# A change to a kernel

A Trainium2 kernel in raw Bass. Each change is traced through the code before it is run; then its result is given, and at the end why.

## The inputs

The reference program's inputs, by name, type and shape:

~~~text
x: float32 [8, 256, 256]
ctx_512: float32 [8, 64, 64]
L0_xattn_Wq: float32 [2048, 256]
L0_xattn_w_kc_q: float32 [16, 128, 192]
L0_xattn_w_kc_kv: float32 [16, 128, 64]
L0_xattn_W_qr: float32 [16, 192, 64]
L0_xattn_W_kr: float32 [16, 64, 64]
L0_xattn_Wo: float32 [256, 2048]
L0_ffn_w_gate_up: float32 [2048, 256]
L0_ffn_w_proj: float32 [256, 1024]
L1_xattn_Wq: float32 [2048, 256]
L1_xattn_w_kc_q: float32 [16, 128, 192]
L1_xattn_w_kc_kv: float32 [16, 128, 64]
L1_xattn_W_qr: float32 [16, 192, 64]
L1_xattn_W_kr: float32 [16, 64, 64]
L1_xattn_Wo: float32 [256, 2048]
L1_ffn_gate_w: float32 [8, 256]
L1_ffn_w1: float32 [8, 256, 176]
L1_ffn_w3: float32 [8, 256, 176]
L1_ffn_w2: float32 [8, 176, 256]
L1_ffn_sw1: float32 [256, 352]
L1_ffn_sw3: float32 [256, 352]
L1_ffn_sw2: float32 [352, 256]
L2_xattn_Wq: float32 [256, 256]
L2_xattn_Wkv_expand: float32 [512, 64]
L2_xattn_Wout: float32 [256, 256]
L2_ffn_Wg: float32 [704, 256]
L2_ffn_Wu: float32 [704, 256]
L2_ffn_Wd: float32 [256, 704]
L2_ffn_Wr: float32 [8, 256]
L2_ffn_Ag: float32 [8, 16, 256]
L2_ffn_Bg: float32 [8, 704, 16]
L2_ffn_Au: float32 [8, 16, 256]
L2_ffn_Bu: float32 [8, 704, 16]
L2_ffn_Ad: float32 [8, 16, 704]
L2_ffn_Bd: float32 [8, 256, 16]
L3_xattn_Wq: float32 [256, 256]
L3_xattn_Wkv_expand: float32 [512, 64]
L3_xattn_Wout: float32 [256, 256]
L3_ffn_gate_w: float32 [256, 8]
L3_ffn_gate_b: float32 [8]
L3_ffn_w1: float32 [8, 256, 1024]
L3_ffn_b1: float32 [8, 1024]
L3_ffn_w2: float32 [8, 1024, 256]
L3_ffn_b2: float32 [8, 256]
~~~

## The kernel

This version passes the check below. Parts that the changes do not touch are left out, as marked.

~~~python
from contextlib import ExitStack
import concourse.bass as bass
from concourse import mybir
F32 = mybir.dt.float32
BF16 = mybir.dt.bfloat16
ALU = mybir.AluOpType
ACT = mybir.ActivationFunctionType
AX = mybir.AxisListType
LAYERS = 8
P = 128
NB = 8
SQ = 256
D = 256
KC = D // P
NT = NB * SQ // P
# ... lines 16 to 20 left out
CQ = 192
HALF = CQ // 2
EPS_LN = 1e-5
EPS_RMS = 1.1920929e-07
E = 8
# ... lines 26 to 31 stand in the diff
    return bass.ds(i, n)
def credit(eng, sem, n):
    eng.sem_inc(sem, n)
def pairs_of_steps(eng, first, step, last, count=NB):
    first(0, 0)
# ... lines 37 to 41 left out
def norm_tables(c, name):
# ... lines 43 to 47 left out
    with nc.Block() as block:
        @block.vector
        def _(dve):
            done = [0]
            def link(ins):
                done[0] += 1
                ins.then_inc(n_chain, 1)
                dve.wait_ge(n_chain, done[0])
# ... lines 56 to 61 left out
            mean, rstd, t0, t1 = c.mean, c.rstd, c.tmp0, c.tmp1
# ... lines 63 to 69 left out
            nc.vector.tensor_scalar(t1[:], t0[:], EPS_LN, None, ALU.add).then_inc(n_var, 1)
# ... lines 71 to 73 left out
        def _(act):
            act.wait_ge(n_var, 1)
            nc.scalar.activation(c.tmp0[:], c.tmp1[:], ACT.Sqrt).then_inc(n_std, 1)
class Attention:
    def __init__(self, c, ctx, name, fills, scale, causal):
# ... lines 79 to 81 left out
        sb = lambda n, s, d=F32: ctx.enter_context(nc.sbuf_tensor(f"{name}_{n}", s, d))
        self.sb = sb
        sem = lambda n: c.sem(f"{name}_{n}")
        self.SC = ctx.enter_context(nc.psum_tensor(f"{name}_scores", [P, 2, H * L], F32))
        self.STG = ctx.enter_context(nc.psum_tensor(f"{name}_staging", [P, 2, 512], F32))
        self.TR = ctx.enter_context(nc.psum_tensor(f"{name}_tail", [P, 2, 512], F32))
        self.xn = sb("xn", [P, 2, 2, D])
        self.xT = sb("xT", [P, KC, SQ])
        self.kv = sb("kv", [P, 2, P])
        self.S = sb("S", [P, 2, H * L])
# ... lines 92 to 95 left out
        self.normed = sem("normed")
# ... lines 97 to 110 left out
        self.added = sem("added")
# ... lines 112 to 211 left out
                def first(b, p):
                    self.head_pe(pe, b, p)
                    self.scores_pe(pe, b, p)
                def step(b, p):
                    self.head_pe(pe, b + 1, 1 - p)
                    self.scores_pe(pe, b + 1, 1 - p)
                    self.tail_pe(pe, b, p)
# ... lines 219 to 221 left out
                def first(b, p):
                    self.head_act(act, b, p)
                    self.scores_act(act, b, p)
                def step(b, p):
                    self.head_act(act, b + 1, 1 - p)
                    self.softmax_act(act, b, p)
                    self.scores_act(act, b + 1, 1 - p)
                    self.tail_act(act, b, p)
                def last(b, p):
                    self.softmax_act(act, b, p)
                    self.tail_act(act, b, p)
# ... lines 233 to 237 left out
                def first(b, p):
                    self.head_dve(dve, b, p)
                    self.scores_dve(dve, b, p)
                def step(b, p):
                    self.head_dve(dve, b + 1, 1 - p)
                    self.softmax_dve(dve, b, p)
                    self.scores_dve(dve, b + 1, 1 - p)
                    self.tail_dve(dve, b, p)
                def last(b, p):
                    self.softmax_dve(dve, b, p)
                    self.tail_dve(dve, b, p)
# ... lines 249 to 271 left out
class Attention0(LatentAttention):
# ... lines 273 to 307 left out
    def fold(self, raw_dram):
        nc, c = self.nc, self.c
        with ExitStack() as ctx:
# ... lines 311 to 317 left out
            PZ, PY, PF = self.STG[:, 0, :], self.STG[:, 1, :], self.TR[:, 0, :]
# ... lines 319 to 390 left out
        nc, n_ch = self.nc, self.NCH
        pe.wait_ge(self.evacuated, 9 * b + 1)
        for ch in range(n_ch):
# ... lines 394 to 429 left out
        for ch in range(self.NCH):
# ... lines 431 to 496 left out
                def _(dve):
                    dve.wait_ge(q_loaded, 32)
                    for j in range(NPAIR):
                        dve.wait_ge(g_ready, j + 1)
                        nc.vector.tensor_tensor(
                            self.G[:, j], self.SC[:, j % 2, 0:512].rearrange("p (c a n) -> p c a n", c=2, a=2),
                            mask[:, j % 2, :, None, :].to_broadcast([P, 2, 2, P]), ALU.mult).then_inc(g_masked, 1)
# ... lines 504 to 516 left out
class HeadAttention(Attention):
    def __init__(self, c, ctx, name):
        super().__init__(c, ctx, name, fills=2, scale=0.25, causal=True)
        self.W = self.sb("weights", [P, 1536])
# ... lines 521 to 528 left out
        self.w_loaded = c.sem(f"{name}_w_loaded")
# ... lines 530 to 532 left out
            def _(sp):
                sp.dma_start(self.W[:], w).then_inc(self.w_loaded, 16)
                sp.dma_start(self.mask[:], mask).then_inc(self.w_loaded, 16)
                sp.wait_ge(self.w_loaded, 32)
# ... lines 537 to 587 left out
                ins = nc.tensor.matmul(self.TR[:, 0, t * D:(t + 1) * D], self.OT[:, g, t * P:(t + 1) * P], wo[:, g, :],
                                       start=(g == 0), stop=(g == 1))
        ins.then_inc(self.out_ready, 1)
    def values_act(self, act, b, p):
# ... lines 592 to 599 stand in the diff
        PX = ctx.enter_context(nc.psum_tensor(f"{name}_px", [P, 2, 512], F32))
        with nc.Block() as block:
            @block.vector
            def _(dve):
                with dve.Fori(0, NB // 2) as i:
# ... lines 605 to 615 stand in the diff
                with pe.Fori(0, NB // 2) as i:
                    for p in range(2):
                        b = 2 * i + p
                        pe.wait_ge(normed, 2 * b + 2)
# ... lines 620 to 626 left out
            def _(act):
                credit(act, copied, 2)
                with act.Fori(0, NB // 2) as i:
                    for p in range(2):
                        b = 2 * i + p
                        act.wait_ge(filled, 2 + b + 1)
                        nc.scalar.activation(XT[:, :, ds(b * SQ, SQ)], PX[:, p, :].rearrange("p (k s) -> p k s", k=KC),
                                             ACT.Copy).then_inc(copied, 1)
def gated(c, ctx, name, XT, W1, W3, W2, n_ch, comb=None, rms=False):
    nc = c.nc
    sb = lambda n, s: ctx.enter_context(nc.sbuf_tensor(f"{name}_{n}", s, F32))
    ps = lambda n, s: ctx.enter_context(nc.psum_tensor(f"{name}_{n}", s, F32))
    S1, HS = sb("silu", [P, 2, TB]), sb("hidden", [P, 2, TB])
    PG, PU, PY = ps("gate", [P, 2, TB]), ps("up", [P, 2, TB]), ps("out", [P, TPB, D])
    gate_ready, up_ready = c.sem(f"{name}_gate_ready"), c.sem(f"{name}_up_ready")
    silu_done, h_done, down_done = c.sem(f"{name}_silu_done"), c.sem(f"{name}_h_done"), c.sem(f"{name}_down_done")
    added = c.sem(f"{name}_added")
    if comb:
        sel, combT = comb
        PC, HG = ps("weight", [P, 2, TB]), sb("gated", [P, 2, TB])
        hg_done = c.sem(f"{name}_hg_done")
    if rms:
        SQH, ones = sb("squares", [P, 2, TB]), sb("ones", [P, 2])
        PS = ps("sum_squares", [P, TPB])
# ... lines 651 to 752 left out
            def _(pool):
                with pool.Fori(0, NBLK) as b:
                    for ch in range(n_ch):
                        n, p = n_ch * b + ch, ch % 2
                        pool.wait_ge(h_done, n + 1)
                        if ch >= 2:
                            pool.wait_ge(down_done, n - 1)
                        nc.gpsimd.tensor_tensor(SQH[:, p, :], HS[:, p, :], HS[:, p, :], ALU.mult).then_inc(sq_done, 1)
def ternary_ffn(c, d):
    nc = c.nc
    NW, F = 6144, 1024
    NG = NW // 64
    with ExitStack() as ctx:
        XT = ctx.enter_context(nc.sbuf_tensor("f0_xT", [P, KC, NB * SQ], F32))
        WGU = ctx.enter_context(nc.sbuf_tensor("f0_wgu", [P, KC, 2 * F], F32))
        WP = ctx.enter_context(nc.sbuf_tensor("f0_wp", [P, F // P, D], F32))
        loaded, chain = c.sem("f0_loaded"), c.sem("f0_quant_chain")
        filled, copied = c.sem("f0_w_filled"), c.sem("f0_w_copied")
        with ExitStack() as q:
# ... lines 772 to 780 left out
            with nc.Block() as block:
                @block.sync
                def _(sp):
                    sp.dma_start(raw[:].rearrange("p g n -> p (g n)"), d["f0_w"]).then_inc(loaded, 16)
                @block.vector
                def _(dve):
                    done = [0]
                    def link(ins):
                        done[0] += 1
                        ins.then_inc(chain, 1)
                        dve.wait_ge(chain, done[0])
# ... lines 792 to 808 left out
                def _(pe):
                    wf = w[:].rearrange("p g n -> p (g n)")
                    pe.wait_ge(chain, n_steps)
                    for f in range(6):
                        if f >= 2:
                            pe.wait_ge(copied, f - 1)
                        for i in range(8):
                            if f < 4:
                                at = (4 * f + i % 4) * D + (i // 4) * P
                            else:
                                at = 16 * D + (i % 2) * F + (4 * (f - 4) + i // 2) * P
# ... lines 820 to 822 left out
                def _(act):
                    for f in range(6):
                        act.wait_ge(filled, f + 1)
                        if f < 4:
                            nc.scalar.activation(WGU[:, :, 512 * f:512 * (f + 1)],
                                                 PW[:, f % 2, :].rearrange("p (k n) -> p k n", k=KC), ACT.Copy
                                                 ).then_inc(copied, 1)
                        else:
                            nc.scalar.activation(WP[:, 4 * (f - 4):4 * (f - 3), :],
                                                 PW[:, f % 2, :].rearrange("p (j n) -> p j n", j=4), ACT.Copy
# ... lines 833 to 844 stand in the diff
    ready, exped = c.sem(f"{name}_logits"), c.sem(f"{name}_route_exp")
# ... lines 846 to 852 stand in the diff
        PT = pctx.enter_context(nc.psum_tensor(f"{name}_pcomb", [P, 2, 512], F32))
        with nc.Block() as block:
            @block.tensor
            def _(pe):
                for t in range(NT):
# ... lines 858 to 861 left out
                if transposed:
                    pe.wait_ge(combined, 4 if by_slot else 1)
# ... lines 864 to 871 left out
            def _(act):
                act.wait_ge(shifted, 1)
                nc.scalar.activation(Pr[:], Pr[:], ACT.Exp).then_inc(exped, 1)
                if transposed:
                    for f in range(NT // 4):
                        act.wait_ge(ct_filled, f + 1)
                        nc.scalar.activation(combT[:, 512 * f:512 * (f + 1)], PT[0:width, f % 2, :], ACT.Copy
                                             ).then_inc(ct_copied, 1)
            @block.vector
            def _(dve):
                done = [0]
                def link(ins):
                    done[0] += 1
                    ins.then_inc(chain, 1)
                    dve.wait_ge(chain, done[0])
                wide = lambda a: a[:, :, None].to_broadcast(S3)
                order = c.order[:, None, :].to_broadcast(S3)
                v = nc.vector
                dve.wait_ge(ready, 1)
                src = PL[:]
                if bias is not None:
                    link(v.tensor_tensor(Pr[:], PL[:], bias[:, None, :].to_broadcast(S3), ALU.add))
                    src = Pr[:]
                link(v.tensor_reduce(m[:], src, AX.X, ALU.max))
                v.tensor_tensor(Pr[:], src, wide(m), ALU.subtract).then_inc(shifted, 1)
# ... lines 897 to 900 left out
                def pick(out, values):
# ... lines 902 to 904 left out
                    link(v.tensor_reduce(m[:], out[:], AX.X, ALU.max))
                    link(v.tensor_tensor(out[:], out[:], wide(m), ALU.is_equal))
                pick(sel1, Pr)
                link(v.scalar_tensor_tensor(t0[:], sel1[:], -2.0, Pr[:], ALU.mult, ALU.add))
                pick(t1, t0)
# ... lines 910 to 915 stand in the diff
                link(v.tensor_tensor(sel1[:], sel1[:], t1[:], ALU.add))
                link(v.tensor_tensor(sel1[:], sel1[:], Pr[:], ALU.mult))
                if renorm:
                    link(v.tensor_reduce(m[:], sel1[:], AX.X, ALU.add))
# ... lines 920 to 923 left out
                v.memset(comb[:, :, E:E + 1], 1.0).then_inc(combined, 1)
    return comb, combT
def moe_gated_ffn(c, d):
    nc = c.nc
    n_ch = 14
    with ExitStack() as ctx:
        sb = lambda n, s: ctx.enter_context(nc.sbuf_tensor(f"f1_{n}", s, F32))
        XT = sb("xT", [P, KC, NB * SQ])
        W1, W3, W2 = sb("w1", [P, KC, n_ch * P]), sb("w3", [P, KC, n_ch * P]), sb("w2", [P, n_ch, D])
        gate, sel = sb("router", [P, KC, E]), sb("sel", [E + 1, n_ch * P])
        loaded = c.sem("f1_loaded")
        with nc.Block() as block:
            @block.sync
            def _(sp):
                sp.dma_start(gate[:], d["f1_gate"]).then_inc(loaded, 16)
                sp.dma_start(sel[:], d["f1_sel"]).then_inc(loaded, 16)
                sp.dma_start(W1[:], d["f1_w1"]).then_inc(loaded, 16)
                sp.dma_start(W3[:], d["f1_w3"]).then_inc(loaded, 16)
                sp.dma_start(W2[:], d["f1_w2"]).then_inc(loaded, 16)
                sp.wait_ge(loaded, 80)
        transpose_x(c, "f1", XT)
        comb, combT = route(c, ctx, "f1", XT, gate, renorm=True, transposed=True)
        gated(c, ctx, "f1", XT, W1, W3, W2, n_ch, comb=(sel, combT))
def lora_ffn(c, d):
    nc = c.nc
    n_ch, R, SLOTS = 6, 16, 2
    F = n_ch * P
    with ExitStack() as ctx:
        sb = lambda n, s: ctx.enter_context(nc.sbuf_tensor(f"f2_{n}", s, F32))
        XT = sb("xT", [P, KC, NB * SQ])
        WG, WU, WD = sb("wg", [P, KC, F]), sb("wu", [P, KC, F]), sb("wd", [P, n_ch, D])
        gate = sb("router", [P, KC, E])
# ... lines 956 to 963 left out
            def _(sp):
                for t, n in ((gate, "gate"), (BB, "b"), (spread, "spread"), (AA, "a"), (WG, "wg"), (WU, "wu"),
                             (WD, "wd"), (AD, "ad"), (BD2, "bd")):
                    sp.dma_start(t[:], d[f"f2_{n}"]).then_inc(loaded, 16)
                sp.wait_ge(loaded, 144)
        transpose_x(c, "f2", XT)
        _, combT = route(c, ctx, "f2", XT, gate, renorm=False, transposed=True, by_slot=True)
# ... lines 971 to 977 left out
        ps = lambda n, s: ctx.enter_context(nc.psum_tensor(f"f2_{n}", s, F32))
        PG, PU, PY, PA = ps("gate_p", [P, 2, TB]), ps("up_p", [P, 2, TB]), ps("out", [P, TPB, D]), ps(
            "down_a", [P, SLOTS, TB])
        sem = lambda n: c.sem(f"f2_{n}")
        low_ready, low_copied, low_masked = sem("low_ready"), sem("low_copied"), sem("low_masked")
        w_ready, w_copied = sem("weights_ready"), sem("weights_copied")
# ... lines 984 to 987 left out
        ta_scaled, ta_summed, y_ready, added = sem("ta_scaled"), sem("ta_summed"), sem("y_ready"), sem("added")
# ... lines 989 to 1021 left out
            def _(dve):
                for b in range(NBLK):
                    for i in range(2):
                        dve.wait_ge(low_copied, 2 * b + i + 1)
                        for slot, mask in ((0, PG), (1, PU)):
                            dve.wait_ge(low_ready, 2 * b + slot + 1)
                            nc.vector.tensor_tensor(TM[:, slot, i, b * TB:(b + 1) * TB], LOW[:, i, :], mask[:, 1, :],
                                                    ALU.mult).then_inc(low_masked, 1)
        def bank(ch, slot=None):
            return (3 * ch + (0 if slot is None else 1 + slot)) % 2
        with nc.Block() as block:
# ... lines 1033 to 1103 left out
            def _(dve):
                credit(dve, added, 1)
                with dve.Fori(0, NBLK) as b:
# ... lines 1107 to 1128 left out
                    nc.vector.tensor_tensor(TA[:, 0, :], TA[:, 0, :], TA[:, 1, :], ALU.add).then_inc(ta_summed, 1)
                    dve.wait_ge(y_ready, b + 1)
                    for t in range(TPB):
                        x = c.X[:, ds(TPB * b + t, 1), :].rearrange("p a d -> p (a d)")
                        nc.vector.tensor_tensor(x, PY[:, t, :], x, ALU.add).then_inc(added, 1)
                    dve.wait_ge(added, 1 + TPB * b + TPB)
# ... lines 1135 to 1139 left out
            def _(pool):
                with pool.Fori(0, NBLK) as b:
                    for ch in range(n_ch):
# ... lines 1143 to 1147 left out
                        for e in range(SLOTS):
                            n = NE * b + 2 * ch + e
                            pool.wait_ge(es_done, n + 1)
                            pool.wait_ge(eu_done, n + 1)
                            if ch:
# ... lines 1153 to 1270 stand in the diff
        rot = ctx.enter_context(nc.sbuf_tensor("rot", [P, NB, L], F32))
        trig = ctx.enter_context(nc.sbuf_tensor("trig", [P, 2, L], F32))
        m_sem, a_sem, s_sem = c.sem("rope_products"), c.sem("rope_sum"), c.sem("bd_zero")
        with nc.Block() as block:
            @block.sync
            def _(sp):
                sp.dma_start(c.ident[:], d["ident"]).then_inc(c.loads, 16)
# ... lines 1278 to 1281 left out
                sp.dma_start(c.order[:], d["order"]).then_inc(c.loads, 16)
                sp.dma_start(c.X[:], d["x"].rearrange("b (t p) d -> p (b t) d", p=P)).then_inc(c.x_loaded, 16)
# ... lines 1284 to 1302 left out
        def _(pool):
            for s in c.handles:
                pool.sem_clear(s)
# ... lines 1306 to 1308 left out
def store(c, out):
    nc = c.nc
    stored = c.sem("stored")
    with nc.Block() as block:
        @block.sync
        def _(sp):
            sp.dma_start(out.rearrange("b (t p) d -> p (b t) d", p=P), c.X[:]).then_inc(stored, 16)
            sp.wait_ge(stored, 16)
def program(nc, d, out, layers):
    with ExitStack() as ctx:
# ... lines 1319 to 1322 left out
        def sem(name):
            c.handles.append(nc.alloc_semaphore(name=name))
            return c.handles[-1]
        c.sem = sem
        sb = lambda n, s, t=F32: ctx.enter_context(nc.sbuf_tensor(n, s, t))
        c.X = sb("X", [P, NT, D])
        c.ident = sb("ident", [P, P])
# ... lines 1330 to 1333 left out
        c.stats = sb("stats", [P, NT, 6])
        c.mean, c.rstd = sb("mean", [P, NT]), sb("rstd", [P, NT])
        c.tmp0, c.tmp1 = sb("tmp0", [P, NT]), sb("tmp1", [P, NT])
        c.order = sb("order", [P, E])
        c.n_norm = [0]
        c.wait_loads = lambda eng: eng.wait_ge(c.loads, 96)
# ... lines 1340 to 1367 left out
        if layers >= 7:
            norm_tables(c, "n6")
            with ExitStack() as a:
                att = HeadAttention(c, a, "a3")
                att.load(d["a3_w"], d["head_mask"])
# ... lines 1373 to 1380 stand in the diff
    d = {"x": g("x")}
    def rows(*parts):
        parts = [p.reshape(p.shape[0], -1) for p in parts]
        o = np.zeros((P, sum(p.shape[1] for p in parts)), np.float32)
        at = 0
        for p in parts:
            o[:p.shape[0], at:at + p.shape[1]] = p
            at += p.shape[1]
        return o
# ... lines 1390 to 1434 left out
    def by_k(w):
        return w.reshape(KC, P, -1).transpose(1, 0, 2)
    n1 = 14 * P
    pad = lambda w: np.concatenate([w, np.zeros((w.shape[0], n1 - w.shape[1]), np.float32)], 1)
    flat = lambda w: w.transpose(1, 0, 2).reshape(D, -1)
# ... lines 1440 to 1442 left out
    w2 = pad(np.concatenate([g("L1_ffn_w2").reshape(-1, D), g("L1_ffn_sw2")], 0).T)
# ... lines 1444 to 1446 left out
    d["order"] = np.tile(np.arange(E, 0, -1, dtype=np.float32), (P, 1))
# ... lines 1448 to 1464 left out
    spread = np.zeros((4, E, 4, E, 16), np.float32)
    for q in range(4):
        spread[q, np.arange(E), q, np.arange(E)] = 1.0
    d["f2_spread"] = spread.reshape(4 * E, 4, P)
# ... lines 1469 to 1476 stand in the diff
    import concourse.bacc as bacc
    from concourse.bass_utils import run_bass_kernel_spmd
    nc = bacc.Bacc("TRN2", target_bir_lowering=False, num_devices=1)
# ... lines 1480 to 1488 left out
~~~

## The check

Each version is built for the chip and then run in the instruction-level simulator with its race detector on. The run must end, and the outputs must be finite and agree with the reference within bounds. A version can fail by a data race, a semaphore race, a deadlock, NaN or inf, wrong values, a read of memory that it has not written, or a refusal by the build. The simulator fills memory that was never written with NaN and refuses most reads of bytes that still belong to an earlier tile.

## Change 1, to the kernel above

~~~diff
--- before.py
+++ after.py
@@ -26,6 +26,9 @@
 TB = 512
 NBLK = NB * SQ // TB
 TPB = TB // P
+CHOICES = 2
+NG = CHOICES * NT + E - 1
+I32, U32 = mybir.dt.int32, mybir.dt.uint32
 class Chip:
     pass
 def ds(i, n):
@@ -592,8 +595,9 @@
         act.wait_ge(self.o_ready, b + 1)
         self.nc.scalar.activation(self.OT[:].rearrange("p g s -> p (g s)"), self.TR[:, 1, :], ACT.Copy
                                   ).then_inc(self.o_copied, 1)
-def transpose_x(c, name, XT):
+def transpose_x(c, name, XT, rows=None):
     nc = c.nc
+    stored = [c.sem(f"{name}_rows_stored{p}") for p in range(2)] if rows is not None else []
     normed, filled, copied = c.sem(f"{name}_normed"), c.sem(f"{name}_xt_filled"), c.sem(f"{name}_xt_copied")
     with ExitStack() as ctx:
         xn = ctx.enter_context(nc.sbuf_tensor(f"{name}_xn", [P, 2, 2, D], F32))
@@ -605,11 +609,26 @@
                     for p in range(2):
                         b = 2 * i + p
                         dve.wait_ge(filled, 2 + b - 1)
+                        if rows is not None:
+                            dve.wait_ge(stored[p], 16 * i + 16)
                         for t in range(2):
                             nc.vector.tensor_scalar(
                                 xn[:, p, t, :], c.X[:, ds(2 * b + t, 1), :].rearrange("p a d -> p (a d)"),
                                 c.mean[:, ds(2 * b + t, 1)], c.rstd[:, ds(2 * b + t, 1)],
                                 ALU.subtract, ALU.mult).then_inc(normed, 1)
+            if rows is not None:
+                @block.sync
+                def _(sp):
+                    for p in range(2):
+                        credit(sp, stored[p], 16)
+                    with sp.Fori(0, NB // 2) as i:
+                        for p in range(2):
+                            b = 2 * i + p
+                            sp.wait_ge(normed, 2 * b + 2)
+                            sp.dma_start(rows[ds(b * SQ, SQ), :].rearrange("(t p) d -> p t d", p=P), xn[:, p]
+                                         ).then_inc(stored[p], 16)
+                    for p in range(2):
+                        sp.wait_ge(stored[p], 16 * (NB // 2) + 16)
             @block.tensor
             def _(pe):
                 credit(pe, filled, 2)
@@ -833,12 +852,13 @@
                                                  ).then_inc(copied, 1)
         transpose_x(c, "f0", XT)
         gated(c, ctx, "f0", XT, WGU[:, :, 0:F], WGU[:, :, F:2 * F], WP, F // P, rms=True)
-def route(c, ctx, name, XT, gate, renorm, bias=None, transposed=False, by_slot=False):
+def route(c, ctx, name, XT, gate, renorm, bias=None, transposed=False, by_slot=False,
+          into=None):
     nc = c.nc
     sb = lambda n, s: ctx.enter_context(nc.sbuf_tensor(f"{name}_{n}", s, F32))
     S3 = [P, NT, E]
     width = 4 * E if by_slot else E + 1
-    comb = sb("comb", [P, NT, width])
+    comb = into[0] if into else sb("comb", [P, NT, width])
     Pr, t0, t1, sel1 = sb("probs", S3), sb("route_t0", S3), sb("route_t1", S3), sb("route_sel", S3)
     m = sb("route_max", [P, NT])
     r = sb("route_inv", [P, NT])
@@ -846,7 +866,7 @@
     chain = c.sem(f"{name}_route_chain")
     shifted = c.sem(f"{name}_route_shifted")
     combined = c.sem(f"{name}_combined")
-    combT = sb("combT", [width, NT * P]) if transposed else None
+    combT = into[1] if into else sb("combT", [width, NT * P]) if transposed else None
     ct_filled, ct_copied = c.sem(f"{name}_ct_filled"), c.sem(f"{name}_ct_copied")
     with ExitStack() as pctx:
         PL = pctx.enter_context(nc.psum_tensor(f"{name}_plogits", [P, NT, E], F32))
@@ -910,6 +930,13 @@
                 if by_slot:
                     for slot, where in enumerate((sel1, t1)):
                         v.tensor_copy(comb[:, :, slot * E:(slot + 1) * E], where[:]).then_inc(combined, 1)
+                    if renorm:
+                        link(v.tensor_tensor(t0[:], sel1[:], t1[:], ALU.add))
+                        link(v.tensor_tensor(t0[:], t0[:], Pr[:], ALU.mult))
+                        link(v.tensor_reduce(m[:], t0[:], AX.X, ALU.add))
+                        link(v.reciprocal(r[:], m[:]))
+                        link(v.tensor_tensor(Pr[:], Pr[:], wide(r), ALU.mult))
+                    for slot, where in enumerate((sel1, t1)):
                         v.tensor_tensor(comb[:, :, (2 + slot) * E:(3 + slot) * E], where[:], Pr[:], ALU.mult
                                         ).then_inc(combined, 1)
                     return
@@ -1153,118 +1180,326 @@
                                 pool.wait_ge(ea_done, n - 1)
                             nc.gpsimd.tensor_tensor(HE[:, e, :], SG[:, e, :], UU[:, e, :], ALU.mult
                                                     ).then_inc(eh_done, 1)
-def moe_gelu_ffn(c, d):
+def dispatch(c, ctx, name, comb):
     nc = c.nc
-    F = 1024
-    n_ch = F // P
-    WC = KC * F + n_ch * D + n_ch
+    NC2 = CHOICES * NT
+    keep = lambda n, s, t: ctx.enter_context(nc.sbuf_tensor(f"{name}_{n}", s, t))
+    token_at, place_of = keep("token_at", [P, NG], U32), keep("place_of", [P, NC2], U32)
+    expert_of, weight = keep("expert_of", [P, NG], I32), keep("weight", [P, NC2], F32)
+    with ExitStack() as tmp:
+        sb = lambda n, s: tmp.enter_context(nc.sbuf_tensor(f"{name}_{n}", s, F32))
+        const = sb("sort_const", [P, 2 * P + (NG + 1) + NT + E * E])
+        at = [0]
+        def part(n):
+            at[0] += n
+            return const[:, at[0] - n:at[0]]
+        below, lanes, tile_starts, ids, before = part(P), part(P), part(NG + 1), part(NT), part(E * E)
+        ones = sb("ones", [P, P])
+        taken, total, scan, place = (sb(n, [P, NT, E]) for n in ("taken", "total", "scan", "place"))
+        full = sb("full", [P, E, NT])
+        tiles, first, end = sb("tiles", [P, E]), sb("first", [P, E]), sb("end", [P, E])
+        pair = sb("pair", [P, E, E])
+        pos = sb("pos", [P, CHOICES, NT])
+        reached, in_tile = sb("reached", [P, NC2, NG + 1]), sb("in_tile", [P, NC2, NG])
+        lane, passed = sb("lane", [P, NC2]), sb("passed", [P, NC2])
+        at_lane = sb("at_lane", [P, NC2, P])
+        done_tiles, ef = sb("done_tiles", [P, NG, E - 1]), sb("expert_f", [P, NG])
+        PR, PS = (tmp.enter_context(nc.psum_tensor(f"{name}_{n}", [P, NT * E], F32)) for n in ("rank", "sum"))
+        PL = tmp.enter_context(nc.psum_tensor(f"{name}_list", [P, NG], F32))
+        c_loaded, chain = c.sem(f"{name}_sort_loaded"), c.sem(f"{name}_sort_chain")
+        taken_ready, ranked, spread_ready, listed = (c.sem(f"{name}_{n}") for n in (
+            "taken_ready", "ranked", "spread_ready", "listed"))
+        n_parts = 4
+        with nc.Block() as block:
+            @block.sync
+            def _(sp):
+                sp.dma_start(const[:], c.d["sort_const"]).then_inc(c_loaded, 16)
+            @block.tensor
+            def _(pe):
+                pe.wait_ge(c_loaded, 16)
+                pe.wait_ge(taken_ready, 1)
+                flat = taken[:].rearrange("p t e -> p (t e)")
+                nc.tensor.matmul(PR[:], below, flat, start=True, stop=True)
+                nc.tensor.matmul(PS[:], ones[:], flat, start=True, stop=True).then_inc(ranked, 1)
+                for n in range(NC2):
+                    pe.wait_ge(spread_ready, n // (NC2 // n_parts) + 1)
+                    ins = nc.tensor.matmul(PL[:], at_lane[:, n, :], in_tile[:, n, :], start=(n == 0),
+                                           stop=(n == NC2 - 1))
+                ins.then_inc(listed, 1)
+            @block.vector
+            def _(dve):
+                done = [0]
+                v = nc.vector
+                def link(ins):
+                    done[0] += 1
+                    ins.then_inc(chain, 1)
+                    dve.wait_ge(chain, done[0])
+                dve.wait_ge(c_loaded, 16)
+                link(v.memset(ones[:], 1.0))
+                v.tensor_tensor(taken[:], comb[:, :, 0:E], comb[:, :, E:2 * E], ALU.add).then_inc(taken_ready, 1)
+                for ch in range(CHOICES):
+                    link(v.tensor_reduce(weight[:, ch * NT:(ch + 1) * NT], comb[:, :, (2 + ch) * E:(3 + ch) * E],
+                                         AX.X, ALU.add))
+                dve.wait_ge(ranked, 1)
+                link(v.tensor_copy(total[:].rearrange("p t e -> p (t e)"), PS[:]))
+                src, dst = total, scan
+                for k in (1, 2, 4, 8):
+                    link(v.tensor_copy(dst[:, 0:k], src[:, 0:k]))
+                    link(v.tensor_tensor(dst[:, k:NT], src[:, k:NT], src[:, 0:NT - k], ALU.add))
+                    src, dst = dst, (place if dst is scan else scan)
+                scanned, other = src, dst
+                link(v.tensor_tensor(full[:], scanned[:, NT - 1, :, None].to_broadcast([P, E, NT]),
+                                     tile_starts[:, None, 0:NT].to_broadcast([P, E, NT]), ALU.is_gt))
+                link(v.tensor_reduce(tiles[:], full[:], AX.X, ALU.add))
+                link(v.tensor_tensor(pair[:], before.rearrange("p (a b) -> p a b", a=E),
+                                     tiles[:, None, :].to_broadcast([P, E, E]), ALU.mult))
+                link(v.tensor_reduce(first[:], pair[:], AX.X, ALU.add))
+                link(v.tensor_tensor(end[:], first[:], tiles[:], ALU.add))
+                link(v.tensor_scalar(first[:], first[:], float(P), None, ALU.mult))
+                link(v.tensor_scalar(end[:], end[:], float(P), None, ALU.mult))
+                link(v.tensor_tensor(other[:], scanned[:], total[:], ALU.subtract))
+                link(v.tensor_tensor(other[:].rearrange("p t e -> p (t e)"), other[:].rearrange("p t e -> p (t e)"),
+                                     PR[:], ALU.add))
+                link(v.tensor_tensor(other[:], other[:], first[:, None, :].to_broadcast([P, NT, E]), ALU.add))
+                for ch in range(CHOICES):
+                    link(v.tensor_tensor(taken[:], other[:], comb[:, :, ch * E:(ch + 1) * E], ALU.mult))
+                    link(v.tensor_reduce(pos[:, ch, :], taken[:], AX.X, ALU.add))
+                flat = pos[:].rearrange("p c t -> p (c t)")
+                link(v.tensor_copy(place_of[:], flat))
+                S = [P, NC2, NG + 1]
+                link(v.tensor_tensor(reached[:], flat[:, :, None].to_broadcast(S),
+                                     tile_starts[:, None, :].to_broadcast(S), ALU.is_ge))
+                link(v.tensor_reduce(passed[:], reached[:], AX.X, ALU.add))
+                link(v.scalar_tensor_tensor(lane[:], passed[:], -float(P), flat, ALU.mult, ALU.add))
+                link(v.tensor_tensor(in_tile[:], reached[:, :, 0:NG], reached[:, :, 1:NG + 1], ALU.subtract))
+                for ch in range(CHOICES):
+                    half = in_tile[:, ch * NT:(ch + 1) * NT, :]
+                    link(v.tensor_tensor(half, half, ids[:, :, None].to_broadcast([P, NT, NG]), ALU.mult))
+                w = NC2 // n_parts
+                for q in range(n_parts):
+                    v.tensor_tensor(at_lane[:, q * w:(q + 1) * w], lane[:, q * w:(q + 1) * w, None]
+                                    .to_broadcast([P, w, P]), lanes[:, None, :].to_broadcast([P, w, P]),
+                                    ALU.is_equal).then_inc(spread_ready, 1)
+                S = [P, NG, E - 1]
+                link(v.tensor_tensor(done_tiles[:], end[:, None, 0:E - 1].to_broadcast(S),
+                                     tile_starts[:, 0:NG, None].to_broadcast(S), ALU.is_le))
+                link(v.tensor_reduce(ef[:], done_tiles[:], AX.X, ALU.add))
+                link(v.tensor_copy(expert_of[:], ef[:]))
+                dve.wait_ge(listed, 1)
+                link(v.tensor_copy(token_at[:], PL[:]))
+    return token_at, place_of, expert_of, weight
+def all_tiles(eng, f):
+    with eng.Fori(0, NG // 2) as i:
+        for p in range(2):
+            f(2 * i + p, i, p)
+    f(NG - 1, NG // 2, 0)
+def piped_tiles(eng, first, step, last):
+    first()
+    with eng.Fori(0, NG // 2 - 1) as i:
+        for p in range(2):
+            step(2 * i + p, i, p, True)
+    step(NG - 3, NG // 2 - 1, 0, True)
+    step(NG - 2, NG // 2 - 1, 1, False)
+    last(NG - 1, NG // 2, 0)
+def combine(c, name, YS, place_of, weight, bias=None, stats=False, out=None):
+    nc = c.nc
+    RING = 8
+    with ExitStack() as ctx:
+        YG = ctx.enter_context(nc.sbuf_tensor(f"{name}_rows_back", [P, RING, D], F32))
+        PB = ctx.enter_context(nc.psum_tensor(f"{name}_bias", [P, 4, 2, D], F32)) if bias else None
+        back = [c.sem(f"{name}_back{r}") for r in range(RING)]
+        used, bias_ready, bias_added = c.sem(f"{name}_back_used"), c.sem(f"{name}_bias_ready"), c.sem(
+            f"{name}_bias_added")
+        order = [(t, ch) for t in range(NT) for ch in range(CHOICES)]
+        with nc.Block() as block:
+            @block.gpsimd
+            def _(pool):
+                for n, (t, ch) in enumerate(order):
+                    r, col = n % RING, ch * NT + t
+                    if n >= RING:
+                        pool.wait_ge(used, n - RING + 1)
+                    nc.gpsimd.indirect_dma_start(YG[:, r, :], None, YS, bass.IndirectOffsetOnAxis(
+                        ap=place_of[:, col:col + 1], axis=0)).then_inc(back[r], 16)
+            if bias:
+                lhs, rhs = bias
+                @block.tensor
+                def _(pe):
+                    for g in range(NT // 2):
+                        if g >= 4:
+                            pe.wait_ge(bias_added, g - 3)
+                        for i in range(2):
+                            t = 2 * g + i
+                            ins = nc.tensor.matmul(PB[:, g % 4, i, :], lhs[:, t * P:(t + 1) * P], rhs,
+                                                   start=True, stop=True)
+                        ins.then_inc(bias_ready, 1)
+            @block.vector
+            def _(dve):
+                for n, (t, ch) in enumerate(order):
+                    r, col = n % RING, ch * NT + t
+                    x = c.X[:, t, :]
+                    if bias and ch == 0 and t % 2 == 0:
+                        dve.wait_ge(bias_ready, t // 2 + 1)
+                        x2 = c.X[:, t:t + 2, :]
+                        nc.vector.tensor_tensor(x2, x2, PB[:, (t // 2) % 4], ALU.add).then_inc(bias_added, 1)
+                        dve.wait_ge(bias_added, t // 2 + 1)
+                    dve.wait_ge(back[r], 16 * (n // RING) + 16)
+                    if ch:
+                        dve.wait_ge(used, n)
+                    nc.vector.scalar_tensor_tensor(x, YG[:, r, :], weight[:, col:col + 1], x, ALU.mult, ALU.add
+                                                   ).then_inc(used, 1)
+                    if ch and stats:
+                        dve.wait_ge(used, n + 1)
+                        nc.vector.bn_stats(c.stats[:, t, :], x)
+            if out is not None:
+                stored = c.sem(f"{name}_stored")
+                @block.sync
+                def _(sp):
+                    for b in range(NB):
+                        sp.wait_ge(used, 2 * CHOICES * (b + 1))
+                        sp.dma_start(out[b].rearrange("(t p) d -> p t d", p=P), c.X[:, 2 * b:2 * b + 2, :]
+                                     ).then_inc(stored, 16)
+                    sp.wait_ge(stored, 16 * NB)
+GELU_F = 1024
+GELU_CH = GELU_F // P
+GELU_STATIC = KC * GELU_F + GELU_CH
+GELU_WC = GELU_STATIC + GELU_CH * D
+def moe_gelu_ffn(c, d, out):
+    nc = c.nc
+    n_ch = GELU_CH
     with ExitStack() as ctx:
         sb = lambda n, s: ctx.enter_context(nc.sbuf_tensor(f"f3_{n}", s, F32))
-        ps = lambda n, s: ctx.enter_context(nc.psum_tensor(f"f3_{n}", s, F32))
-        XT = sb("xT", [P, KC, NB * SQ])
-        W = sb("w", [P, 2, WC])
+        sem = lambda n: c.sem(f"f3_{n}")
+        W = sb("w", [P, E, GELU_WC])
+        s_loaded, w_loaded = sem("small_loaded"), sem("w_loaded")
         small = sb("small", [P, KC * E + E + D])
-        sem = lambda n: c.sem(f"f3_{n}")
-        s_loaded, w_loaded = sem("small_loaded"), [sem("w_loaded0"), sem("w_loaded1")]
         gate = small[:, 0:KC * E].rearrange("p (k e) -> p k e", k=KC)
+        XN = nc.dram_tensor("f3_rows", (NB * SQ, D), F32, kind="Internal").ap()
+        YS = nc.dram_tensor("f3_results", (NG * P, D), F32, kind="Internal").ap()
+        combT = sb("comb_t", [4 * E, NT * P])
         with nc.Block() as block:
             @block.sync
             def _(sp):
                 sp.dma_start(small[:], d["f3_small"]).then_inc(s_loaded, 16)
-                for p in range(2):
-                    sp.dma_start(W[:, p, :], d["f3_w"][p]).then_inc(w_loaded[p], 16)
+                for e in range(E):
+                    sp.dma_start(W[:, e, :], d["f3_w"][e]).then_inc(w_loaded, 16)
                 sp.wait_ge(s_loaded, 16)
-        transpose_x(c, "f3", XT)
-        comb, combT = route(c, ctx, "f3", XT, gate, renorm=True, bias=small[:, KC * E:KC * E + E], transposed=True)
-        HS = sb("hidden", [P, 2, TB])
-        b2 = small[0:E, KC * E + E:]
-        PH, PY = ps("up", [P, 2, TB]), ps("out", [P, TPB, D])
-        PB = ps("bias", [P, 2, 2, D])
-        up_ready, h_done, down_done, y_ready, added = (sem("up_ready"), sem("h_done"), sem("down_done"),
-                                                       sem("y_ready"), sem("added"))
-        bias_ready, bias_added = sem("bias_ready"), sem("bias_added")
-        def w1(p, ch):
-            return lambda k: W[:, p, k * F + ch * P:k * F + (ch + 1) * P]
-        def w2(p, ch):
-            return W[:, p, KC * F + ch * D:KC * F + (ch + 1) * D]
-        def b1(p, ch):
-            return W[:, p, KC * F + n_ch * D + ch:KC * F + n_ch * D + ch + 1]
-        with nc.Block() as block:
-            @block.sync
-            def _(sp):
-                with sp.Fori(1, E // 2) as i:
+        with ExitStack() as r:
+            comb = sb("comb4", [P, NT, 4 * E])
+            XT = r.enter_context(nc.sbuf_tensor("f3_xT", [P, KC, NB * SQ], F32))
+            transpose_x(c, "f3", XT, rows=XN)
+            route(c, r, "f3", XT, gate, renorm=True, bias=small[:, KC * E:KC * E + E], transposed=True, by_slot=True,
+                  into=(comb, combT))
+        token_at, place_of, expert_of, weight = dispatch(c, ctx, "f3", comb)
+        with ExitStack() as m:
+            mb = lambda n, s: m.enter_context(nc.sbuf_tensor(f"f3_{n}", s, F32))
+            ps = lambda n, s: m.enter_context(nc.psum_tensor(f"f3_{n}", s, F32))
+            XG, XGT, WS = mb("rows_in", [P, 2, D]), mb("rows_t", [P, 2, D]), mb("w_static", [P, 2, GELU_STATIC])
+            HS, YB = mb("hidden", [P, 2, n_ch * P]), mb("rows_out", [P, 2, D])
+            PX, PH, PY = ps("rows_p", [P, 2, 512]), ps("up", [P, 2, n_ch * P]), ps("down", [P, 2, 512])
+            gathered, y_stored = [sem("gathered0"), sem("gathered1")], [sem("y_stored0"), sem("y_stored1")]
+            x_read, xt_copied, w_copied = sem("x_read"), sem("rows_t_copied"), sem("w_copied")
+            up_ready, h_done, down_done, y_copied = sem("up_ready"), sem("h_done"), sem("down_done"), sem("y_copied")
+            which = lambda eng, g: eng.value_load(expert_of[0:1, ds(g, 1)], min_val=0, max_val=E - 1)
+            with nc.Block() as block:
+                @block.gpsimd
+                def _(pool):
+                    credit(pool, x_read, 2)
+                    for g in range(NG):
+                        pool.wait_ge(x_read, 2 + g - 1)
+                        nc.gpsimd.indirect_dma_start(XG[:, g % 2, :], None, XN, bass.IndirectOffsetOnAxis(
+                            ap=token_at[:, g:g + 1], axis=0)).then_inc(gathered[g % 2], 16)
+                @block.tensor
+                def _(pe):
+                    pe.wait_ge(w_loaded, 16 * E)
+                    credit(pe, y_copied, 2)
+                    def turn(g, i, p):
+                        pe.wait_ge(gathered[p], 16 * i + 16)
+                        for k in range(KC):
+                            ins = nc.tensor.transpose(PX[:, p, k * P:(k + 1) * P], XG[:, p, k * P:(k + 1) * P],
+                                                      c.ident[:])
+                        ins.then_inc(x_read, 1)
+                    def up(g, p):
+                        pe.wait_ge(xt_copied, g + 1)
+                        pe.wait_ge(w_copied, g + 1)
+                        for ch in range(n_ch):
+                            for k in range(KC):
+                                ins = nc.tensor.matmul(PH[:, p, ch * P:(ch + 1) * P],
+                                                       WS[:, p, k * GELU_F + ch * P:k * GELU_F + (ch + 1) * P],
+                                                       XGT[:, p, k * P:(k + 1) * P], start=(k == 0), stop=(k == KC - 1))
+                            ins.then_inc(up_ready, 1)
+                    def down(g, p):
+                        e = which(pe, g)
+                        pe.wait_ge(h_done, n_ch * g + n_ch)
+                        pe.wait_ge(y_copied, 2 + g - 1)
+                        for ch in range(n_ch):
+                            w2 = W[:, ds(e, 1), GELU_STATIC + ch * D:GELU_STATIC + (ch + 1) * D]
+                            ins = nc.tensor.matmul(PY[:, p, 0:D], HS[:, p, ch * P:(ch + 1) * P],
+                                                   w2.rearrange("p a d -> p (a d)"),
+                                                   start=(ch == 0), stop=(ch == n_ch - 1))
+                        ins.then_inc(down_done, 1)
+                    def first():
+                        turn(0, 0, 0)
+                        turn(1, 0, 1)
+                        up(0, 0)
+                    def step(g, i, p, more):
+                        up(g + 1, 1 - p)
+                        if more:
+                            turn(g + 2, i + 1, p)
+                        down(g, p)
+                    piped_tiles(pe, first, step, lambda g, i, p: down(g, p))
+                @block.scalar
+                def _(act):
+                    def copy(g, p):
+                        act.wait_ge(x_read, 2 + g + 1)
+                        nc.scalar.activation(XGT[:, p, :], PX[:, p, 0:D], ACT.Copy).then_inc(xt_copied, 1)
+                    def gelu(g, p):
+                        for ch in range(n_ch):
+                            act.wait_ge(up_ready, n_ch * g + ch + 1)
+                            if ch == 0 and not (isinstance(g, int) and g < 2):
+                                act.wait_ge(down_done, g - 1)
+                            b1 = WS[:, p, KC * GELU_F + ch:KC * GELU_F + ch + 1]
+                            nc.scalar.activation(HS[:, p, ch * P:(ch + 1) * P], PH[:, p, ch * P:(ch + 1) * P],
+                                                 ACT.Gelu_apprx_tanh, bias=b1).then_inc(h_done, 1)
+                    def first():
+                        copy(0, 0)
+                        copy(1, 1)
+                        gelu(0, 0)
+                    def step(g, i, p, more):
+                        gelu(g + 1, 1 - p)
+                        if more:
+                            copy(g + 2, p)
+                    piped_tiles(act, first, step, lambda g, i, p: None)
+                @block.vector
+                def _(dve):
                     for p in range(2):
-                        sp.wait_ge(down_done, (2 * i + p - 1) * NBLK * n_ch)
-                        sp.dma_start(W[:, p, :], d["f3_w"][ds(2 * i + p, 1)].rearrange("a p n -> p (a n)")
-                                     ).then_inc(w_loaded[p], 16)
-            @block.tensor
-            def _(pe):
-                for g in range(NT // 2):
-                    if g >= 2:
-                        pe.wait_ge(bias_added, g - 1)
-                    for i in range(2):
-                        t = 2 * g + i
-                        ins = nc.tensor.matmul(PB[:, g % 2, i, :], combT[0:E, t * P:(t + 1) * P], b2,
-                                               start=True, stop=True)
-                    ins.then_inc(bias_ready, 1)
-                with pe.Fori(0, E // 2) as i:
-                    for p in range(2):
-                        with pe.Fori(0, NBLK) as b:
-                            m = (2 * i + p) * NBLK + b
-                            pe.wait_ge(w_loaded[p], 16 * i + 16)
-                            def down(ch):
-                                pe.wait_ge(h_done, n_ch * m + ch + 1)
-                                if ch == 0:
-                                    pe.wait_ge(added, 1 + TPB * m)
-                                for t in range(TPB):
-                                    ins = nc.tensor.matmul(PY[:, t, :], HS[:, ch % 2, t * P:(t + 1) * P], w2(p, ch),
-                                                           start=(ch == 0 and t % 2 == 0), stop=(ch == n_ch - 1),
-                                                           skip_group_check=True)
-                                ins.then_inc(down_done, 1)
-                            for ch in range(n_ch):
-                                if ch >= 2:
-                                    pe.wait_ge(h_done, n_ch * m + ch - 1)
-                                for k in range(KC):
-                                    ins = nc.tensor.matmul(PH[:, ch % 2, :], w1(p, ch)(k), XT[:, k, ds(b * TB, TB)],
-                                                           start=(k == 0), stop=(k == KC - 1))
-                                ins.then_inc(up_ready, 1)
-                                if ch:
-                                    down(ch - 1)
-                            down(n_ch - 1)
-            @block.scalar
-            def _(act):
-                with act.Fori(0, E // 2) as i:
-                    for p in range(2):
-                        act.wait_ge(w_loaded[p], 16 * i + 16)
-                        with act.Fori(0, NBLK) as b:
-                            m = (2 * i + p) * NBLK + b
-                            for ch in range(n_ch):
-                                act.wait_ge(up_ready, n_ch * m + ch + 1)
-                                if ch >= 2:
-                                    act.wait_ge(down_done, n_ch * m + ch - 1)
-                                nc.scalar.activation(HS[:, ch % 2, :], PH[:, ch % 2, :], ACT.Gelu_apprx_tanh,
-                                                     bias=b1(p, ch)).then_inc(h_done, 1)
-            @block.vector
-            def _(dve):
-                for g in range(NT // 2):
-                    dve.wait_ge(bias_ready, g + 1)
-                    x = c.X[:, 2 * g:2 * g + 2, :]
-                    ins = nc.vector.tensor_tensor(x, x, PB[:, g % 2], ALU.add)
-                    ins.then_inc(bias_added, 1)
-                dve.wait_ge(bias_added, NT // 2)
-                credit(dve, added, 1)
-                with dve.Fori(0, E // 2) as i:
-                    for p in range(2):
-                        e = 2 * i + p
-                        with dve.Fori(0, NBLK) as b:
-                            m = e * NBLK + b
-                            dve.wait_ge(down_done, n_ch * m + n_ch)
-                            for t in range(TPB):
-                                x = c.X[:, ds(TPB * b + t, 1), :].rearrange("p a d -> p (a d)")
-                                w = comb[:].rearrange("p t e -> p (t e)")[:, ds((TPB * b + t) * (E + 1) + e, 1)]
-                                nc.vector.scalar_tensor_tensor(x, PY[:, t, :], w, x, ALU.mult, ALU.add
-                                                               ).then_inc(added, 1)
-                dve.wait_ge(added, 1 + TPB * E * NBLK)
+                        credit(dve, y_stored[p], 16)
+                    dve.wait_ge(w_loaded, 16 * E)
+                    def copy_w(g, p):
+                        e = which(dve, g)
+                        nc.vector.tensor_copy(WS[:, p, :], W[:, ds(e, 1), 0:GELU_STATIC].rearrange("p a d -> p (a d)")
+                                              ).then_inc(w_copied, 1)
+                    def copy_y(g, i, p):
+                        dve.wait_ge(y_stored[p], 16 * i + 16)
+                        dve.wait_ge(down_done, g + 1)
+                        nc.vector.tensor_copy(YB[:, p, :], PY[:, p, 0:D]).then_inc(y_copied, 1)
+                    def first():
+                        copy_w(0, 0)
+                        copy_w(1, 1)
+                    def step(g, i, p, more):
+                        if more:
+                            dve.wait_ge(h_done, n_ch * g + n_ch)
+                            copy_w(g + 2, p)
+                        copy_y(g, i, p)
+                    piped_tiles(dve, first, step, copy_y)
+                @block.sync
+                def _(sp):
+                    def store_y(g, i, p):
+                        sp.wait_ge(y_copied, 2 + g + 1)
+                        sp.dma_start(YS[ds(g * P, P), :], YB[:, p, :]).then_inc(y_stored[p], 16)
+                    all_tiles(sp, store_y)
+                    sp.wait_ge(y_stored[0], 16 * (NG // 2 + 1) + 16)
+                    sp.wait_ge(y_stored[1], 16 * (NG // 2) + 16)
+        combine(c, "f3", YS, place_of, weight, bias=(combT, small[0:4 * E, KC * E + E:]), out=out)
 def setup(c, d):
     nc = c.nc
     with ExitStack() as ctx:
@@ -1373,8 +1608,9 @@
                 att.run()
         if layers >= 8:
             norm_tables(c, "n7")
-            moe_gelu_ffn(c, d)
-        store(c, out)
+            moe_gelu_ffn(c, d, out)
+        else:
+            store(c, out)
 def _layouts(inp):
     import numpy as np
     g = lambda n: np.asarray(inp[n])
@@ -1469,8 +1705,15 @@
     w1 = g("L3_ffn_w1").reshape(E, KC, P, 1024).transpose(0, 2, 1, 3).reshape(E, P, -1)
     w2 = g("L3_ffn_w2").reshape(E, 8, P, D).transpose(0, 2, 1, 3).reshape(E, P, -1)
     b1 = g("L3_ffn_b1").reshape(E, 8, P).transpose(0, 2, 1)
-    d["f3_w"] = np.concatenate([w1, w2, b1], 2)
-    d["f3_small"] = rows(by_k(g("L3_ffn_gate_w")), np.broadcast_to(g("L3_ffn_gate_b"), (P, E)), g("L3_ffn_b2"))
+    d["f3_w"] = np.concatenate([w1, b1, w2], 2)
+    b2 = np.concatenate([np.zeros((2 * E, D), np.float32), g("L3_ffn_b2"), g("L3_ffn_b2")])
+    d["f3_small"] = rows(by_k(g("L3_ffn_gate_w")), np.broadcast_to(g("L3_ffn_gate_b"), (P, E)), b2)
+    i, e = np.arange(P), np.arange(E)
+    d["sort_const"] = rows((i[:, None] < i[None, :]).astype(np.float32),
+                           np.tile(i.astype(np.float32) - P, (P, 1)),
+                           np.tile(P * np.arange(NG + 1, dtype=np.float32), (P, 1)),
+                           (P * np.arange(NT)[None, :] + i[:, None]).astype(np.float32),
+                           np.tile((e[None, :] < e[:, None]).astype(np.float32).reshape(1, -1), (P, 1)))
     return d
 def kernel(**inputs):
     import numpy as np
~~~

### Trace

1. The hunks in order.
   - Constants: `CHOICES`, `NG` = 2·16+8−1 = 39, integer dtypes.
   - `transpose_x`: optional `rows` store, two `stored` semaphores.
   - `route`: buffers through `into`, and a renormalisation in the by-slot branch.
   - `moe_gelu_ffn` becomes `dispatch` (a sort by expert), gathered tiles with PX/PH/PY, and `combine`.
   - `program`: the last layer stores `out` itself.
   - `_layouts`: `f3_w` as w1, b1, w2; `b2` padded to 32 rows; `sort_const`.

2. `transpose_x` with rows. DVE waits `stored[p], 16 * i + 16`; sp credits 16 per slot. At i=0 the credit suffices. At i=1 the wait is 32, met by the first store of that slot. At i=3 it is 64, and the closing wait is 80 = 16+4·16. The store of slot p waits `normed, 2 * b + 2`, so only one store is in flight per semaphore. XN holds token 256b+128t+p, and the sort ids `P * t + i` use the same numbering.

3. `route`. Does PE still see four increments? Two copies and two products give 4, matching `combined, 4 if by_slot`. The added chain forms t0 = sel1+t1, multiplies by Pr, reduces, takes the reciprocal and scales Pr, each under `link`. Lines 897 to 900 are left out, but a softmax divided beforehand would cancel in this ratio. Rows 16 to 31 of combT carry weights, and the padded `b2` has zeros in rows 0 to 15, so the bias product is the weighted bias over K=32.

4. `dispatch`, ranks. `below[i,j] = i<j` as the stationary operand gives PR[j] = the count of earlier lanes; PS gives column totals. Both are read after `ranked`, which sits on the later matmul. `ones` is linked before `taken_ready`. The scan runs k=1 total→scan, k=2 scan→place, k=4 place→scan, k=8 scan→place; hence scanned=place and other=scan, with total intact. Tiles per expert = ceil(total/128), and the sum is at most 32+7 = 39, so positions stay below 39·128.

5. `dispatch`, list. passed = tile+1, so lane = pos−128·(tile+1), from −128 to −1; `lanes` is i−128 and matches. `reached` has 40 columns and `in_tile` 39. PE part n waits `n // 8 + 1`, n=31 waiting 4, equal to the four increments. Empty lanes give token 0, a valid row. `done_tiles` counts ends ≤ 128g over seven experts, giving 0 to 7. `c.d["sort_const"]` needs an attribute set somewhere; lines 1319 to 1322 are left out, so that point remains open.

6. Space. W is 8·4104·4 = 131328 bytes per partition. comb_t adds 8192, X 16384, small 1120, comb4 2048. The sort adds roughly 33 KiB and the tile stage 30784 bytes, giving around 190 KiB, below the 208 KiB the Trainium skill gives as usable. PSUM in the tile stage: PX 2, PH 4, PY 2 banks, exactly 8. The semaphore count cannot be formed from the printed lines.

7. Tile loops. Fori(0, 18) covers g=0 to 35; then 36 and 37, last 38. `turn(38)` waits 16·19+16 = 320, the twenty even gathers. pool at g=2 waits x_read 3, meaning credit 2 plus turn 0. The final y_stored waits are 336 and 320: credits plus 20 and 19 stores.

8. Deadlock? PE step g: up(g+1), turn(g+2), down(g). ACT step g: gelu(g+1), copy(g+2). gelu(g+1) waits down_done g, meaning down(g−1), issued a step earlier. up(g+1) needs copy(g+1) and copy_w(g+1), done in step g−1. DVE copies w(g+2) after `h_done` 8g+8. No cycle. At g=0, gelu(1) waits down_done 0, already met.

9. Slot reuse between tiles. turn(g+2) overwrites PX[p] after up(g+1) waited xt_copied g+2, so copy(g) is done. copy(g+2) overwrites XGT[p] after gelu(g+1) saw all of up(g+1), hence up(g) is done. HS[p] is guarded by down_done. PY[p] is guarded by `y_copied, 2 + g - 1`. PH[p] is rewritten two tiles on, after down waited for that tile's gelu.

10. Within one tile, is PH safe by bank? `PH ... [P, 2, n_ch * P]` has 1024 fp32 per p, 4096 bytes, two banks. Chunks ch=0 to 3 fill one 2 KiB bank, 4 to 7 the next. PE does `ins.then_inc(up_ready, 1)` after each ch and goes straight to ch+1, with no wait inside the loop. ACT at ch waits `up_ready, n_ch * g + ch + 1` and then reads `PH[:, p, ch * P:(ch + 1) * P]`.

11. With g=0: up_ready=1 releases ACT onto columns 0 to 127 of bank 0, while PE writes columns 128 to 255 of bank 0 on all four quadrants. A middle tile repeats this: up_ready 8g+2 releases a read of ch=1 while ch=2 is written. ch=3 against ch=4 is across banks and clean; ch=7 ends the tile. No semaphore from ACT holds PE before the next ch. The Trainium skill's PSUM page says two engines on one bank × quadrant collide even on disjoint columns, and it names a TensorE write against a ScalarE read. The removed code gave each chunk its own bank with `[P, 2, TB]`; here four chunks share one. The bytes themselves are disjoint, so only bank-level checking would object.

12. `combine`. YG slot reuse waits `used, n - 7`; back[r] reaches 16·(n//8)+16 with one gather in flight per slot. PB has four banks; g=4 waits bias_added 1, the release of bank 0. The two bias matmuls of a bank finish before `bias_ready`. The store of b waits used 4(b+1). These accesses are ordered.

13. Weighing. Arithmetic, counts and slot reuse hold. The fault met first is the unordered PE write and ACT read inside one PH bank, present from the first tile. What remains uncertain is whether the check judges PSUM by bank or by bytes, along with the unseen `c.d` and the semaphore total. The forecast is a PSUM bank conflict.

Verdict before the run: it fails with a data race (chance of passing: 45 in 100).

### Result

The version failed with a data race.

~~~text
PsumBankConflict: PSUM bank conflict (core 0): Activation READ(f3_up) and the earlier PE WRITE(f3_up) both use PSUM bank 2, partitions 0-31, and nothing orders them: the earlier instruction is PE instruction #4166 and engine Activation is only synchronized with PE instructions through #4160.
Prior Instruction I-8385 :  PE Matmult out=[dt.float32@f3_up_set+384:[[2048, 128], [1, 128]]] in=[dt.float32@f3_rows_t_set+128:[[512, 128], [1, 128]], dt.float32@f3_w_static_set+1408:[[4112, 128], [1, 128]]] start_tensor_calc=False stop_tensor_calc=True tile_size=(128, 128) tile_position=(0, 0)  update:S[f3_up_ready]++1
Current Instruction I-8864 : ACT Activation wait:S[f3_up_ready]>=1 out=[dt.float32@f3_hidden_set:[[2048, 128], [1, 128]]] in=[dt.float32@f3_up_set:[[2048, 128], [1, 128]], dt.float32@f3_w_static_set+2048:[[4112, 128], [1, 1]], 1, 0] func=ActivationFunctionType.Gelu_apprx_tanh  update:S[f3_h_done]++1
~~~

## Trying a fix

Steps 10 and 11 found it. The Activation at `f3_up` column 0 waits `f3_up_ready` >= 1, covering PE #4160; #4166, six matmuls later, writes column 384, chunk 3, in bank 2. ACT must wait for all four chunks of a bank; banks then separate both engines without stalling PE.

~~~diff
--- before.py
+++ after.py
@@ -1455,5 +1455,5 @@
                     def gelu(g, p):
                         for ch in range(n_ch):
-                            act.wait_ge(up_ready, n_ch * g + ch + 1)
+                            act.wait_ge(up_ready, n_ch * g + 4 * (ch // 4) + 4)
                             if ch == 0 and not (isinstance(g, int) and g < 2):
                                 act.wait_ge(down_done, g - 1)
~~~

Chunks 0 to 3 now wait for 8g+4 and chunks 4 to 7 for 8g+8, so PE has left the bank before ACT reads it. PE reuses that `p` only after `down` waited for all eight `h_done`. `up` waits for nothing inside its loop, so no deadlock arises; counts and space are unchanged. PX, PY and PB already signal per bank. The remaining risk is a fault in the later tiles or in `combine` that the early stop hid. Chance of passing: 86 in 100.

The patched version passed the check.

The run confirms that the patched version passes the whole check, so the early stop hid no later fault that the check finds; it was not run on a chip. The patch cures the fault: the read now follows the last write to its bank. It gives up ACT's start on a bank while PE still fills it, but keeps chunks 4 to 7 free to overlap the reads of chunks 0 to 3. The printed code shows no other place to mend.

## Why change 1 failed

The rule comes from the message and the Trainium skill's PSUM page: two engines may not touch one bank × quadrant without an order, even at different columns. Before the change, `PH` was `[P, 2, TB]`, which gave each chunk a bank of its own, so a count per chunk was also a count per bank.

Hardware (not run) is exposed to the same fault when the two accesses overlap in time: the page measures a TensorE write against a ScalarE read in one bank × quadrant as `PSUM_COLLISION`, and says that colliding readers mostly get wrong data.

The trace in hindsight. The forecast was right. Steps 10 and 11 decided it, and they hold. Step 11 named chunk 1's write against chunk 0's read; the message prints chunk 3's write against the same read, which is the same fault.

Step 13's doubt whether PSUM is judged "by bank or by bytes" is settled by the message: by bank. The open points on `c.d` and the semaphore total in steps 5 and 6 rested on unprinted lines. This build reached simulation and the patched version passed, so neither stops the check. Step 3's view of the softmax division also rested on left-out lines.

To carry over. When a change packs several separately signalled matmul outputs into one PSUM bank, check that each read by another engine is ordered, before or after, against every write to the same bank and quadrant, and not merely against the writes to its own columns. Here the reader waits for the bank's last write; a wait that holds PE's next write there until the read is done would order them too.
